# A change to a kernel

A Trainium2 kernel in raw Bass. Each change is traced through the code before it is run; then its result is given, and at the end why.

## The inputs

From the reference program:

~~~python
kernel_name = 'mk_seq_postln_d2_jaxref_r4_781a82'
~~~

The reference program's inputs, by name, type and shape:

~~~text
L0_attn_x: float32 [8, 512, 256]
L0_attn_in_proj_w: float32 [1024, 256]
L0_attn_conv_w: float32 [512, 1, 4]
L0_attn_conv_b: float32 [512]
L0_attn_x_proj_w: float32 [257, 512]
L0_attn_dt_proj_w: float32 [512, 1]
L0_attn_dt_proj_b: float32 [512]
L0_attn_A_log: float32 [1, 128]
L0_attn_norm_w: float32 [512]
L0_attn_out_proj_w: float32 [256, 512]
L0_ffn_w1_w: float32 [1024, 256]
L0_ffn_w1_s: float32 [1024]
L0_ffn_w2_w: float32 [1024, 256]
L0_ffn_w2_s: float32 [1024]
L0_ffn_h1_w: float32 [1024, 1024]
L0_ffn_h1_s: float32 [1024]
L0_ffn_h2_w: float32 [1024, 1024]
L0_ffn_h2_s: float32 [1024]
L0_ffn_w3_w: float32 [256, 1024]
L0_ffn_w3_s: float32 [256]
L1_attn_w_qkv: float32 [768, 256]
L1_attn_w_swiglu: float32 [512, 256]
L1_attn_w_out: float32 [256, 256]
L1_ffn_gate_w: float32 [256, 8]
L1_ffn_fc_w: float32 [8, 256, 1024]
L1_ffn_proj_w: float32 [8, 1024, 256]
~~~

## The kernel

This version passes the check below. Parts that the changes do not touch are left out, as marked.

~~~python
from contextlib import ExitStack
import concourse.bass as bass
from concourse import mybir
import numpy as np
F32 = mybir.dt.float32
BF16 = mybir.dt.bfloat16
U32 = mybir.dt.uint32
ALU = mybir.AluOpType
ACT = mybir.ActivationFunctionType
P = 128
BATCH, SEQ, DIM = 8, 512, 256
INNER = 512
STATE = 128
TAPS = 4
HID = 1024
EXPERTS = 8
TT = SEQ // P
KD = DIM // P
KI = INNER // P
KH = HID // P
PARTS = 3
BLK = 32
BANK = 512
LN_EPS = 1e-5
RMS_EPS = 1.1920929e-07
FIRST = 1
def hold(eng, passed):
    eng.sem_inc(passed, 1)
def project_phase(nc, bank, d):
    with ExitStack() as ctx:
        def sb(name, shape, dt=F32):
            return ctx.enter_context(nc.sbuf_tensor(name, shape, dt))
        counts = []
        def sem(name):
            counts.append(ctx.enter_context(nc.semaphore(name)))
            return counts[-1]
        def dma_sem(name):
            return ctx.enter_context(nc.semaphore(name))
# ... lines 39 to 88 left out
        def _(sp):
            for q in counts:
                sp.sem_inc(q, FIRST)
            for dst, src in ((wx, "wxT"), (wbc, "wbcT"), (cw, "conv_w"), (cb, "conv_b"),
                             (dtw, "dt_w"), (dtb, "dt_b"), (ident, "ident")):
                sp.dma_start(dst[:], d[src]).then_inc(w_in, 16)
            with sp.Fori(0, BATCH // 2) as pair:
                for h in range(2):
                    s = pair * 2 + h
                    for c in range(2):
                        sp.wait_ge(bc_cp, FIRST + s * 2 + c + 1)
                        sp.dma_start(d["BC"][s * 2 + c], bc[:, c]).then_inc(bc_out, 16)
                    for i in range(TT):
                        n = s * TT + i
                        sp.wait_ge(hi_ok, FIRST + n * 2 + 2)
                        sp.wait_ge(mid_ok, FIRST + n * 2 + 2)
                        sp.wait_ge(lo_ok, FIRST + n * 2 + 2)
                        for v in range(2):
                            for c in range(PARTS):
                                sp.dma_start(d["STEP"][v, c, n],
                                             part[:, i % 2, v, c]).then_inc(part_out, 16)
                        if i == 0:
                            sp.wait_ge(bc_out, 16 * 2 * (s + 1))
                            sp.sem_inc(bc_free, 1)
                        sp.wait_ge(part_out, 16 * 2 * PARTS * (n + 1))
                        sp.sem_inc(part_free, 1)
        @block.gpsimd
        def _(pool):
            with pool.Fori(0, BATCH // 2) as pair:
                for h in range(2):
                    s = pair * 2 + h
                    pool.wait_ge(xi_ps, FIRST + s * KI)
                    pool.dma_start(xT[:, h], d["xT"][s]).then_inc(x_in, 16)
        @block.tensor
        def _(pe):
            pe.wait_ge(w_in, 16 * 7)
            with pe.Fori(0, BATCH // 2) as pair:
                for h in range(2):
                    s = pair * 2 + h
                    pe.wait_ge(x_in, 16 * (s + 1))
                    pe.wait_ge(val_ok, FIRST + s * 2 * TT)
                    for e in range(KI):
                        for k in range(KD):
                            mm = pe.matmul(bank[:, e], wx[:, k, e * P:(e + 1) * P], xT[:, h, k],
                                           start=(k == 0), stop=(k == KD - 1))
                        mm.then_inc(xi_ps, 1)
                    pe.wait_ge(xc_ok, FIRST + (s + 1) * KI)
                    pe.wait_ge(bc_cp, FIRST + s * 2)
                    for c in range(2):
                        for k in range(KI):
                            mm = pe.matmul(bank[:, 4 + c], wbc[:, k, 1 + c * STATE:1 + (c + 1) * STATE],
                                           xc[:, k], start=(k == 0), stop=(k == KI - 1))
                        mm.then_inc(bc_ps, 1)
                    pe.wait_ge(r_cp, FIRST + s)
                    for i in range(TT):
                        for k in range(KI):
                            mm = pe.matmul(bank[:, 6, i:i + 1], xc[:, k, i * P:(i + 1) * P], wbc[:, k, 0:1],
                                           start=(k == 0), stop=(k == KI - 1))
                    mm.then_inc(r_ps, 1)
                    pe.wait_ge(xi_cp, FIRST + (s + 1) * KI)
                    for i in range(TT):
                        for k in range(KI):
                            mm = pe.transpose(bank[:, i, k * P:(k + 1) * P], xc[:, k, i * P:(i + 1) * P],
                                              ident[:])
                        mm.then_inc(u_ps, 1)
        @block.scalar
        def _(act):
            with act.Fori(0, BATCH // 2) as pair:
                for h in range(2):
                    s = pair * 2 + h
                    act.wait_ge(pad0, FIRST + 1)
                    act.wait_ge(tap, FIRST + s * KI * TAPS)
                    for e in range(KI):
                        act.wait_ge(xi_ps, FIRST + s * KI + e + 1)
                        act.activation(xpad[:, e, TAPS - 1:], bank[:, e], ACT.Copy).then_inc(xi_cp, 1)
                    act.wait_ge(u_ps, FIRST + s * TT)
                    for e in range(KI):
                        act.wait_ge(tap, FIRST + (s * KI + e + 1) * TAPS)
                        act.activation(xc[:, e], conv[:, e], ACT.Silu).then_inc(xc_ok, 1)
                    act.wait_ge(bc_free, FIRST + s)
                    for c in range(2):
                        act.wait_ge(bc_ps, FIRST + s * 2 + c + 1)
                        act.activation(bc[:, c], bank[:, 4 + c], ACT.Copy).then_inc(bc_cp, 1)
                    for i in range(TT):
                        n, j = s * TT + i, i % 2
                        act.wait_ge(pre_ok, FIRST + n + 1)
                        act.activation(mag[:, j], pre[:, j], ACT.Abs).then_inc(abs_ok, 1)
                        act.wait_ge(abs_ok, FIRST + n + 1)
                        act.activation(mag[:, j], mag[:, j], ACT.Exp, scale=-1.0).then_inc(exp_ok, 1)
                        act.wait_ge(one_ok, FIRST + n + 1)
                        act.activation(lnw[:, j], one[:, j], ACT.Ln).then_inc(ln_ok, 1)
                        act.wait_ge(part_free, FIRST + n)
                        for v in range(2):
                            act.wait_ge(val_ok, FIRST + n * 2 + v + 1)
                            act.activation(part[:, j, v, 0], val[:, j, v], ACT.Copy).then_inc(hi_ok, 1)
                        for v in range(2):
                            act.wait_ge(rest_ok, FIRST + n * 2 + v + 1)
                            act.activation(part[:, j, v, 1], rest[:, j, v], ACT.Copy).then_inc(mid_ok, 1)
        @block.vector
        def _(dve):
            dve.memset(xpad[:, :, 0:TAPS - 1], 0.0).then_inc(pad0, 1)
            dve.wait_ge(w_in, 16 * 7)
            dve.wait_ge(pad0, FIRST + 1)
            with dve.Fori(0, BATCH // 2) as pair:
                for h in range(2):
                    s = pair * 2 + h
                    dve.wait_ge(xc_ok, FIRST + s * KI)
                    for e in range(KI):
                        dve.wait_ge(xi_cp, FIRST + s * KI + e + 1)
                        for t in range(TAPS):
                            at = (s * KI + e) * TAPS + t
                            if t == 0:
                                dve.tensor_scalar(conv[:, e], xpad[:, e, 0:SEQ], cw[:, e, 0:1], cb[:, e:e + 1],
                                                  ALU.mult, ALU.add).then_inc(tap, 1)
                            else:
                                dve.wait_ge(tap, FIRST + at)
                                dve.scalar_tensor_tensor(out=conv[:, e], in0=xpad[:, e, t:t + SEQ],
                                                         scalar=cw[:, e, t:t + 1], in1=conv[:, e],
                                                         op0=ALU.mult, op1=ALU.add).then_inc(tap, 1)
                    dve.wait_ge(r_ps, FIRST + s + 1)
                    dve.tensor_copy(r[:, :], bank[:, 6, 0:TT]).then_inc(r_cp, 1)
                    dve.wait_ge(r_cp, FIRST + s + 1)
                    for i in range(TT):
                        n, j = s * TT + i, i % 2
                        dve.scalar_tensor_tensor(out=pre[:, j], in0=dtw[:], scalar=r[:, i:i + 1], in1=dtb[:],
                                                 op0=ALU.mult, op1=ALU.add).then_inc(pre_ok, 1)
                        dve.wait_ge(exp_ok, FIRST + n + 1)
                        dve.tensor_scalar(one[:, j], mag[:, j], 1.0, None, ALU.add).then_inc(one_ok, 1)
                        dve.wait_ge(one_ok, FIRST + n + 1)
                        dve.wait_ge(ln_ok, FIRST + n + 1)
                        dve.scalar_tensor_tensor(out=mag[:, j], in0=one[:, j], scalar=-1.0, in1=mag[:, j],
                                                 op0=ALU.add, op1=ALU.subtract).then_inc(err_ok, 1)
                        dve.wait_ge(err_ok, FIRST + n + 1)
                        dve.tensor_tensor(lnw[:, j], lnw[:, j], mag[:, j], ALU.subtract).then_inc(log_ok, 1)
                        dve.wait_ge(log_ok, FIRST + n + 1)
                        dve.wait_ge(hi_ok, FIRST + n * 2)
                        dve.scalar_tensor_tensor(out=val[:, j, 0], in0=pre[:, j], scalar=0.0, in1=lnw[:, j],
                                                 op0=ALU.max, op1=ALU.add).then_inc(val_ok, 1)
                        dve.wait_ge(val_ok, FIRST + n * 2 + 1)
                        dve.wait_ge(u_ps, FIRST + n + 1)
                        dve.tensor_tensor(val[:, j, 1], val[:, j, 0], bank[:, i], ALU.mult).then_inc(val_ok, 1)
                        for v in range(2):
                            dve.wait_ge(hi_ok, FIRST + n * 2 + v + 1)
                            dve.wait_ge(val_ok, FIRST + n * 2 + v + 1)
                            dve.tensor_tensor(rest[:, j, v], val[:, j, v], part[:, j, v, 0],
                                              ALU.subtract).then_inc(rest_ok, 1)
                        for v in range(2):
                            dve.wait_ge(mid_ok, FIRST + n * 2 + v + 1)
                            dve.wait_ge(rest_ok, FIRST + n * 2 + v + 1)
                            dve.tensor_tensor(part[:, j, v, 2], rest[:, j, v], part[:, j, v, 1],
                                              ALU.subtract).then_inc(lo_ok, 1)
LANES = 4
TEAMS = BATCH // LANES
GROUP = 4
CHUNKS = BLK // GROUP
UNITS = LANES * BLK
READS = LANES * CHUNKS
HALVES = 2
TURNS = SEQ // (HALVES * BLK)
POOL_COLS = 352
DT_BANKS, V_BANKS, Y_BANKS = 2, 4, LANES // 2
A_SLOTS = 6
H_SLOTS = 2 * LANES * GROUP
CREDIT = HALVES * UNITS
def scan_phase(nc, bank, d):
    with ExitStack() as ctx:
        def sb(name, shape, dt=F32):
            return ctx.enter_context(nc.sbuf_tensor(name, shape, dt))
        def sem(name):
            return ctx.enter_context(nc.semaphore(name))
        pick = sb("s_pick", [P, BLK, P], BF16)
        a_log = sb("s_a_log", [P, 1])
        a_neg = sb("s_a_neg", [P, 2])
        step = sb("s_step", [P, HALVES, LANES, 2, INNER], BF16)
        bcol = sb("s_bcol", [P, HALVES, LANES, BLK])
        ccol = sb("s_ccol", [P, HALVES, LANES, BLK])
        cdiag = sb("s_cdiag", [P, HALVES, LANES, GROUP, CHUNKS, 32])
        decay = sb("s_decay", [P, A_SLOTS, INNER])
        kept = sb("s_kept", [P, LANES, INNER])
        h = sb("s_h", [P, H_SLOTS, INNER])
        y = sb("s_y", [P, Y_BANKS, INNER])
        w_in = sem("s_w_in")
        zeroed = sem("s_zeroed")
        a_ok = sem("s_a_ok")
        in_blk = [sem(f"s_in_blk{k}") for k in range(HALVES)]
        diag_ok = sem("s_diag_ok")
        dt_ps = sem("s_dt_ps")
        v_ps = sem("s_v_ps")
        decay_ok = sem("s_decay_ok")
        pool_kept = sem("s_pool_kept")
        dve_kept = sem("s_dve_kept")
        h_ok = sem("s_h_ok")
        h_zero = sem("s_h_zero")
        read_ok = sem("s_read_ok")
        y_cp = sem("s_y_cp")
        y_out = sem("s_y_out")
        passed = sem("s_passed")
        sp_passed = sem("s_sp_passed")
        block = ctx.enter_context(nc.Block())
        DT0, V0, Y0 = 0, DT_BANKS, DT_BANKS + V_BANKS
        IN_ONE = LANES * (2 * PARTS + 2) * 16
        def turns(team, it):
            return team * TURNS + it
        @block.sync
        def _(sp):
            sp.dma_start(pick[:], d["pick"]).then_inc(w_in, 16)
            sp.dma_start(a_log[:], d["A_log"]).then_inc(w_in, 16)
            with sp.Fori(0, TEAMS) as team:
                with sp.Fori(0, TURNS) as it:
                    n = turns(team, it)
                    for k in range(HALVES):
                        sp.wait_ge(h_ok, n * (HALVES * UNITS) + CREDIT + (k + 1 - HALVES) * UNITS)
                        hold(sp, sp_passed)
                        sp.wait_ge(diag_ok, n * (HALVES * LANES) + CREDIT + (k + 1 - HALVES) * LANES)
                        hold(sp, sp_passed)
                        for b in range(LANES):
                            s = team * LANES + b
                            for v in range(2):
                                for c in range(PARTS):
                                    sp.dma_start(step[c * BLK:(c + 1) * BLK, k, b, v],
                                                 d["STEP_BLK"][v, c, s * (SEQ // BLK) + it * HALVES + k]
                                                 ).then_inc(in_blk[k], 16)
                            for c, dst in ((0, bcol), (1, ccol)):
                                sp.dma_start(dst[:, k, b],
                                             d["BC"][s * 2 + c, :, bass.ds((it * HALVES + k) * BLK, BLK)]
                                             ).then_inc(in_blk[k], 16)
        @block.tensor
        def _(pe):
            pe.sem_inc(read_ok, CREDIT)
            pe.wait_ge(w_in, 32)
            pe.wait_ge(zeroed, 2)
            with pe.Fori(0, TEAMS) as team:
                with pe.Fori(0, TURNS) as it:
                    n = turns(team, it)
                    u0 = n * (HALVES * UNITS)
                    def read_out(g, b):
                        k, c = g // CHUNKS, g % CHUNKS
                        pe.wait_ge(h_ok, u0 + CREDIT + (g + 1) * GROUP * LANES - LANES + b + 1)
                        if c == 0:
                            pe.wait_ge(diag_ok, (n * HALVES + k) * LANES + CREDIT + b + 1)
                        if c == 0 and b % 2 == 0:
                            pe.wait_ge(y_cp, (n * HALVES + k) * Y_BANKS + CREDIT + b // 2 + 1 - Y_BANKS)
                        for q in range(GROUP):
                            slot = ((g * GROUP + q) * LANES + b) % H_SLOTS
                            mm = pe.matmul(bank[q * 32:(q + 1) * 32, Y0 + b // 2], cdiag[:, k, b, q, c],
                                           h[:, slot], start=(c == 0 and b % 2 == 0),
                                           stop=(c == CHUNKS - 1 and b % 2 == 1))
                        mm.then_inc(read_ok, 1)
                    for k in range(HALVES):
                        pe.wait_ge(in_blk[k], (n + 1) * IN_ONE)
                        for t in range(BLK):
                            for b in range(LANES):
                                u = k * UNITS + LANES * t + b
                                pe.wait_ge(decay_ok, u0 + CREDIT + u + 1 - DT_BANKS)
                                pe.matmul(bank[:, DT0 + u % DT_BANKS], pick[:, t], step[:, k, b, 0],
                                          start=True, stop=True).then_inc(dt_ps, 1)
                                pe.wait_ge(h_ok, u0 + CREDIT + u + 1 - V_BANKS)
                                pe.matmul(bank[:, V0 + u % V_BANKS], pick[:, t], step[:, k, b, 1],
                                          start=True, stop=True).then_inc(v_ps, 1)
                            g = k * CHUNKS + t // GROUP
                            if g:
                                read_out(g - 1, t % GROUP)
                    for b in range(LANES):
                        read_out(HALVES * CHUNKS - 1, b)
        @block.scalar
        def _(act):
            act.sem_inc(decay_ok, CREDIT)
            act.sem_inc(y_cp, CREDIT)
            act.dma_start(a_neg[:, 0:1], d["A_log"]).then_inc(y_out, 16)
            act.wait_ge(y_out, 16)
            act.wait_ge(w_in, 32)
            act.activation(a_neg[:, 0:1], a_log[:], ACT.Exp).then_inc(a_ok, 1)
            act.wait_ge(a_ok, 1)
            act.activation(a_neg[:, 1:2], a_neg[:, 0:1], ACT.Copy, scale=-1.0).then_inc(a_ok, 1)
            act.wait_ge(a_ok, 2)
            with act.Fori(0, TEAMS) as team:
                with act.Fori(0, TURNS) as it:
                    n = turns(team, it)
                    u0 = n * (HALVES * UNITS)
                    def y_copy(k, j):
                        act.wait_ge(read_ok, (n * HALVES + k + 1) * READS + CREDIT - (LANES - 2 * j - 2))
                        at = (n * HALVES + k) * Y_BANKS + j
                        act.wait_ge(y_out, 16 + 16 * GROUP * 2 * at)
                        act.activation(y[:, j], bank[:, Y0 + j], ACT.Copy).then_inc(y_cp, 1)
                        act.wait_ge(y_cp, at + CREDIT + 1)
                        for b in range(2 * j, 2 * j + 2):
                            s = team * LANES + b
                            for q in range(GROUP):
                                row = q * 32 + b % 2 * CHUNKS
                                act.dma_start(d["Y_BLK"][s * (SEQ // BLK) + it * HALVES + k, q],
                                              y[row:row + CHUNKS, j]).then_inc(y_out, 16)
                    for u in range(HALVES * UNITS):
                        act.wait_ge(dt_ps, u0 + u + 1)
                        act.wait_ge(pool_kept, u0 + CREDIT + u + 1 - A_SLOTS)
                        act.wait_ge(dve_kept, u0 + CREDIT + u + 1 - A_SLOTS)
                        act.activation(decay[:, u % A_SLOTS], bank[:, DT0 + u % DT_BANKS], ACT.Exp,
                                       scale=a_neg[:, 1:2]).then_inc(decay_ok, 1)
                        k, late = u // UNITS, u % UNITS
                        if k and late in (12, 19):
                            y_copy(k - 1, late // 19)
                    for j in range(Y_BANKS):
                        y_copy(HALVES - 1, j)
            act.wait_ge(y_out, 16 + 16 * GROUP * BATCH * (SEQ // BLK))
        def kept_waits(eng, team, u0, u):
            eng.wait_ge(decay_ok, u0 + CREDIT + u + 1)
            eng.wait_ge(h_ok, u0 + CREDIT + u + 1 - LANES)
            if u < LANES:
                eng.wait_ge(h_zero, (team + 1) * LANES)
        @block.gpsimd
        def _(pool):
            pool.memset(step[PARTS * BLK:], 0.0).then_inc(zeroed, 1)
            pool.sem_inc(pool_kept, CREDIT)
            pool.sem_inc(diag_ok, CREDIT)
            with pool.Fori(0, TEAMS) as team:
                with pool.Fori(0, TURNS) as it:
                    n = turns(team, it)
                    u0 = n * (HALVES * UNITS)
                    def diagonals(k):
                        pool.wait_ge(in_blk[k], (n + 1) * IN_ONE)
                        pool.wait_ge(zeroed, 2)
                        pool.wait_ge(read_ok, (n * HALVES + k + 1 - HALVES) * READS + CREDIT)
                        for b in range(LANES):
                            flat = cdiag[:, k, b].rearrange("p q c m -> p q (c m)")
                            first = b % 2 * CHUNKS
                            hold(pool, passed)
                            pool.tensor_copy(flat[:, :, first:first + 33 * (CHUNKS - 1) + 1:33],
                                             ccol[:, k, b].rearrange("p (c q) -> p q c", q=GROUP)
                                             ).then_inc(diag_ok, 1)
                    for u in range(HALVES * UNITS):
                        if u % UNITS == LANES:
                            diagonals(u // UNITS)
                        kept_waits(pool, team, u0, u)
                        pool.tensor_tensor(kept[:, u % LANES, 0:POOL_COLS], decay[:, u % A_SLOTS, 0:POOL_COLS],
                                           h[:, (u - LANES) % H_SLOTS, 0:POOL_COLS], ALU.mult).then_inc(pool_kept, 1)
        @block.vector
        def _(dve):
            dve.memset(cdiag[:], 0.0).then_inc(zeroed, 1)
            dve.sem_inc(dve_kept, CREDIT)
            dve.sem_inc(h_ok, CREDIT)
            with dve.Fori(0, TEAMS) as team:
                dve.wait_ge(read_ok, team * (TURNS * HALVES * READS) + CREDIT)
                for b in range(LANES):
                    dve.memset(h[:, H_SLOTS - LANES + b], 0.0).then_inc(h_zero, 1)
                with dve.Fori(0, TURNS) as it:
                    n = turns(team, it)
                    u0 = n * (HALVES * UNITS)
                    def keep(u):
                        kept_waits(dve, team, u0, u)
                        dve.tensor_tensor(kept[:, u % LANES, POOL_COLS:], decay[:, u % A_SLOTS, POOL_COLS:],
                                          h[:, (u - LANES) % H_SLOTS, POOL_COLS:], ALU.mult).then_inc(dve_kept, 1)
                    keep(0)
                    for u in range(HALVES * UNITS):
                        k, t, b = u // UNITS, u % UNITS // LANES, u % LANES
                        if u + 1 < HALVES * UNITS:
                            keep(u + 1)
                        dve.wait_ge(pool_kept, u0 + CREDIT + u + 1)
                        dve.wait_ge(dve_kept, u0 + CREDIT + u + 1)
                        dve.wait_ge(v_ps, u0 + u + 1)
                        if u % (GROUP * LANES) == b:
                            dve.wait_ge(read_ok, n * (HALVES * READS) + CREDIT
                                        + (u // (GROUP * LANES) - 2) * LANES + b + 1)
                        if u % UNITS == 0:
                            dve.wait_ge(in_blk[k], (n + 1) * IN_ONE)
                        dve.scalar_tensor_tensor(out=h[:, u % H_SLOTS], in0=bank[:, V0 + u % V_BANKS],
                                                 scalar=bcol[:, k, b, t:t + 1], in1=kept[:, b],
                                                 op0=ALU.mult, op1=ALU.add).then_inc(h_ok, 1)
def mix_phase(nc, bank, d, out):
    with ExitStack() as ctx:
        def sb(name, shape, dt=F32):
            return ctx.enter_context(nc.sbuf_tensor(name, shape, dt))
        def sem(name):
            return ctx.enter_context(nc.semaphore(name))
        names = {"wz": [P, KD, INNER], "wo": [P, KI, DIM], "w1": [P, KD, HID], "w2": [P, KD, HID],
                 "h1": [P, KH, HID], "h2": [P, KH, HID], "w3": [P, KH, DIM], "qkv": [P, KD, 3 * DIM],
                 "swi": [P, KD, 2 * DIM], "wout": [P, KD, DIM], "gate": [P, KD, EXPERTS],
                 "s1": [P, KH], "s2": [P, KH], "sh1": [P, KH], "sh2": [P, KH], "s3": [P, DIM],
                 "norm_w": [P, INNER], "ident": [P, P], "lane": [P, EXPERTS]}
        w = {k: sb("m_" + k, shape) for k, shape in names.items()}
        fc = sb("m_fc", [P, 2, KD, HID])
        pj = sb("m_pj", [P, 2, KH, DIM])
        xT = sb("m_xT", [P, KD, SEQ])
        x = sb("m_x", [P, TT, DIM])
        xn = sb("m_xn", [P, TT, DIM])
        cT = sb("m_cT", [P, KD, SEQ])
        ha = sb("m_ha", [P, KH, SEQ])
        hb = sb("m_hb", [P, KH, SEQ])
        st = sb("m_st", [P, TT, 6])
        mv = sb("m_mv", [P, TT, 2])
# ... lines 477 to 487 left out
        def S(name):
            if name not in sems:
                sems[name] = sem("m_" + name)
            return sems[name]
        DMA_SEMS = "w_in y_in x_in xT_in fc_in pj_in out_dma".split()
        all_sems = """w_in const_ok y_in x_in xT_in z_ps z_ok sq rs_ln rs_ok g1 g_ok gT_ps gT_ok o_ps
            pre st_ok mv_ok ln_l ln_ok lnx xt_ps xt_a xt_v gate_ps up_ps silu_ok hid_ok h1_ps h1_ok h2_ps h2_ok
            w3_ps w3_s xsq xrs_l xrs_ok xr_c xr_ok xnT_ps xnT_a xnT_v qk_ps v_ps qk_sq qk_l qk_rs qk_n qkT_ps eq_ok ew_ok kv_ok
            one_ok cw_ok ckv_ok d1_ok den_ok rec_ok yc_ok uv_ps sg_ok hh_ok at_ps lg_ps top_l nmx_ok ex_ok top_e ix_ok ixf_ok
            sel0_ok sel_ok gsum grec gw_ok fc_in pj_in fc_ps fc_ok pj_ps acc out_ok out_dma passed sp_passed""".split()
        for n in all_sems:
            S(n)
        yt, sz, gT = ha[:, 0:KI], ha[:, KI:], hb[:, 0:KI]
        NW = len(names)
        @block.sync
        def _(sp):
            for name, q in sems.items():
                if name not in DMA_SEMS:
                    sp.sem_inc(q, FIRST)
            for k in names:
                sp.dma_start(w[k][:], d[k]).then_inc(S("w_in"), 16)
            with sp.Fori(0, BATCH) as s:
                sp.wait_ge(S("fc_ok"), FIRST + s * EXPERTS * KH)
                hold(sp, S("sp_passed"))
                sp.wait_ge(S("pj_ps"), FIRST + s * EXPERTS * TT)
                hold(sp, S("sp_passed"))
                sp.dma_start(yt, d["Y_TILES"][s]).then_inc(S("y_in"), 16)
                sp.wait_ge(S("out_ok"), FIRST + s)
                hold(sp, S("sp_passed"))
                sp.dma_start(x[:], d["x_tiles"][s]).then_inc(S("x_in"), 16)
                for e in range(EXPERTS):
                    sp.wait_ge(S("fc_ps"), FIRST + (s * EXPERTS + e) * KH + 2 * KH - 2 * KH)
                    hold(sp, S("sp_passed"))
                    sp.dma_start(fc[:, e % 2], d["fc"][e]).then_inc(S("fc_in"), 16)
                    sp.wait_ge(S("pj_ps"), FIRST + (s * EXPERTS + e) * TT)
                    hold(sp, S("sp_passed"))
                    sp.dma_start(pj[:, e % 2], d["pj"][e]).then_inc(S("pj_in"), 16)
                sp.wait_ge(S("lnx"), FIRST + (s + 1) * 4 * TT)
                hold(sp, S("sp_passed"))
                sp.dma_start(out[s], xn[:]).then_inc(S("out_dma"), 16)
                sp.wait_ge(S("out_dma"), 16 * (s + 1))
                sp.sem_inc(S("out_ok"), 1)
        @block.gpsimd
        def _(pool):
            pool.memset(eps_ln, LN_EPS).then_inc(S("const_ok"), 1)
            pool.memset(eps_rms, RMS_EPS).then_inc(S("const_ok"), 1)
            with pool.Fori(0, BATCH) as s:
                pool.wait_ge(S("z_ps"), FIRST + s * TT)
                pool.dma_start(xT[:], d["xT"][s]).then_inc(S("xT_in"), 16)
        @block.tensor
        def _(pe):
            pe.wait_ge(S("w_in"), 16 * NW)
            def product(dst, lhs, rhs, n):
                for k in range(n):
                    mm = pe.matmul(dst, lhs(k), rhs(k), start=(k == 0), stop=(k == n - 1))
                return mm
            def turn(s, which, src_sem, src_n, first_bank, free):
                for i in range(TT):
                    pe.wait_ge(src_sem, FIRST + src_n + i + 1)
                    if i == 0:
                        for f, n in free:
                            pe.wait_ge(f, FIRST + n)
                    for k in range(KD):
                        mm = pe.transpose(bank[:, first_bank + k, i * P:(i + 1) * P],
                                          xn[:, i, k * P:(k + 1) * P], w["ident"][:])
                mm.then_inc(S(which), 1)
            with pe.Fori(0, BATCH) as s:
                pe.wait_ge(S("xT_in"), 16 * (s + 1))
                pe.wait_ge(S("lnx"), FIRST + s * 4 * TT)
# ... lines 557 to 559 left out
                for i in range(TT):
                    pe.wait_ge(S("g_ok"), FIRST + s * TT + i + 1)
                    for k in range(KI):
                        mm = pe.transpose(bank[:, 4 + i, k * P:(k + 1) * P], yt[:, i, k * P:(k + 1) * P],
                                          w["ident"][:])
                    mm.then_inc(S("gT_ps"), 1)
                for i in range(TT):
                    pe.wait_ge(S("gT_ok"), FIRST + s * TT + i + 1)
# ... lines 568 to 612 left out
                for c in range(2 * KD):
                    for i in range(TT):
                        mm = pe.transpose(bank[:, c, i * P:(i + 1) * P], ha[:, i, c * P:(c + 1) * P], w["ident"][:])
                    mm.then_inc(S("qkT_ps"), 1)
                pe.wait_ge(S("yc_ok"), FIRST + (s + 1) * KD)
                for f in range(2 * KD):
# ... lines 619 to 627 left out
                for i in range(TT):
                    mm = product(bank[:, 4, i * EXPERTS:(i + 1) * EXPERTS], lambda k: cT[:, k, i * P:(i + 1) * P],
                                 lambda k: w["gate"][:, k], KD)
                mm.then_inc(S("lg_ps"), 1)
                def up(e):
                    pe.wait_ge(S("fc_in"), 16 * (s * EXPERTS + e + 1))
                    for j in range(KH):
                        n = (s * EXPERTS + e) * KH + j
                        if e or j >= 4:
                            pe.wait_ge(S("fc_ok"), FIRST + n - 3)
                        product(bank[:, j % 4], lambda k: fc[:, e % 2, k, j * P:(j + 1) * P], lambda k: cT[:, k], KD
                                ).then_inc(S("fc_ps"), 1)
                def down(e):
                    hid = (ha, hb)[e % 2]
                    pe.wait_ge(S("pj_in"), 16 * (s * EXPERTS + e + 1))
                    pe.wait_ge(S("fc_ok"), FIRST + (s * EXPERTS + e + 1) * KH)
                    for i in range(TT):
                        if e:
                            pe.wait_ge(S("acc"), FIRST + (s * (EXPERTS - 1) + e - 1) * TT + i + 1)
                        elif i == 0:
                            pe.wait_ge(S("gw_ok"), FIRST + (s + 1) * TT)
                        product(bank[:, 4 + i, 0:DIM], lambda k: hid[:, k, i * P:(i + 1) * P],
                                lambda k: pj[:, e % 2, k], KH).then_inc(S("pj_ps"), 1)
                up(0)
                for e in range(EXPERTS):
                    if e + 1 < EXPERTS:
                        up(e + 1)
                    down(e)
        @block.scalar
        def _(act):
            act.wait_ge(S("w_in"), 16 * NW)
            act.wait_ge(S("const_ok"), FIRST + 2)
            def inverse_root(dst, src, scale, eps, ln_sem, ok_sem, n):
                act.activation(dst, src, ACT.Ln, bias=eps, scale=scale).then_inc(ln_sem, 1)
                act.wait_ge(ln_sem, FIRST + n + 1)
                act.activation(dst, dst, ACT.Exp, scale=-0.5).then_inc(ok_sem, 1)
            def norm(s, m):
                act.wait_ge(S("mv_ok"), FIRST + (s * 4 + m + 1) * TT)
                inverse_root(sm[:, 0:TT], mv[:, :, 1], 1.0, eps_ln, S("ln_l"), S("ln_ok"), s * 4 + m)
            with act.Fori(0, BATCH) as s:
                act.wait_ge(S("y_in"), 16 * (s + 1))
                act.wait_ge(S("pj_ps"), FIRST + s * EXPERTS * TT)
                for i in range(TT):
                    act.activation(hb[:, KI + i], yt[:, i], ACT.Square, accum_out=sm[:, 8 + i:9 + i]
                                   ).then_inc(S("sq"), 1)
                act.wait_ge(S("sq"), FIRST + (s + 1) * TT)
                inverse_root(sm[:, 12:16], sm[:, 8:12], 1.0 / INNER, eps_rms, S("rs_ln"), S("rs_ok"), s)
                for i in range(TT):
                    act.wait_ge(S("z_ps"), FIRST + s * TT + i + 1)
                    act.activation(sz[:, i], bank[:, i], ACT.Silu).then_inc(S("z_ok"), 1)
                for i in range(TT):
                    act.wait_ge(S("gT_ps"), FIRST + s * TT + i + 1)
                    act.activation(gT[:, :, i * P:(i + 1) * P],
                                   bank[:, 4 + i].rearrange("p (k t) -> p k t", k=KI), ACT.Copy
                                   ).then_inc(S("gT_ok"), 1)
                norm(s, 0)
                act.wait_ge(S("xt_ps"), FIRST + 2 * s + 1)
                act.activation(cT[:, 0], bank[:, 4], ACT.Copy).then_inc(S("xt_a"), 1)
                for j in range(KH):
                    act.wait_ge(S("gate_ps"), FIRST + s * KH + j + 1)
# ... lines 688 to 706 left out
                act.wait_ge(S("xnT_ps"), FIRST + s + 1)
                act.activation(cT[:, 0], bank[:, 0], ACT.Copy).then_inc(S("xnT_a"), 1)
                for i in range(TT):
                    act.wait_ge(S("qk_ps"), FIRST + s * TT + i + 1)
# ... lines 711 to 724 left out
                act.wait_ge(S("xt_ps"), FIRST + 2 * s + 2)
                act.activation(cT[:, 0], bank[:, 0], ACT.Copy).then_inc(S("xt_a"), 1)
                act.wait_ge(S("nmx_ok"), FIRST + s + 1)
                for i in range(TT):
                    act.activation(ex[:, i], bank[:, 4, i * EXPERTS:(i + 1) * EXPERTS], ACT.Exp,
                                   bias=sm[:, 40 + i:41 + i]).then_inc(S("ex_ok"), 1)
                for e in range(EXPERTS):
                    hid = (ha, hb)[e % 2]
                    for j in range(KH):
                        act.wait_ge(S("fc_ps"), FIRST + (s * EXPERTS + e) * KH + j + 1)
                        if j == 0 and e >= 2:
                            act.wait_ge(S("pj_ps"), FIRST + (s * EXPERTS + e - 1) * TT)
                        elif j == 0:
# ... lines 738 to 741 left out
        def _(dve):
# ... lines 743 to 757 left out
            with dve.Fori(0, BATCH) as s:
# ... lines 759 to 763 left out
                for i in range(TT):
                    dve.wait_ge(S("g1"), FIRST + s * TT + i + 1)
                    dve.tensor_tensor(yt[:, i], yt[:, i], w["norm_w"][:], ALU.mult).then_inc(S("g_ok"), 1)
                dve.wait_ge(S("x_in"), 16 * (s + 1))
                for i in range(TT):
# ... lines 769 to 866 left out
                    for i in range(TT):
                        n = (s * EXPERTS + e) * TT + i
                        dve.wait_ge(S("pj_ps"), FIRST + n + 1)
                        if e:
                            dve.wait_ge(S("acc"), FIRST + (s * (EXPERTS - 1) + e - 1) * TT + i + 1)
                        dve.scalar_tensor_tensor(out=x[:, i], in0=bank[:, 4 + i, 0:DIM],
                                                 scalar=gw[:, i, e:e + 1], in1=x[:, i] if e else xn[:, i],
                                                 op0=ALU.mult, op1=ALU.add
                                                 ).then_inc(S("acc" if e < EXPERTS - 1 else "pre"), 1)
                norm(s, 3, x)
def block_kernel(nc, d, out):
    with ExitStack() as ctx:
        bank = ctx.enter_context(nc.psum_tensor("bank", [P, 8, BANK], F32))
        step = nc.dram_tensor("step_parts", (2 * PARTS * BATCH * SEQ, INNER), BF16, kind="Internal").ap()
        bcm = nc.dram_tensor("b_and_c", (BATCH * 2 * STATE, SEQ), F32, kind="Internal").ap()
        y = nc.dram_tensor("y_scan", (BATCH * SEQ, INNER), F32, kind="Internal").ap()
        d = dict(d)
        d["STEP"] = step.rearrange("(v c n p) d -> v c n p d", v=2, c=PARTS, p=P)
        d["STEP_BLK"] = step.rearrange("(v c n p) d -> v c n p d", v=2, c=PARTS, p=BLK)
        d["BC"] = bcm.rearrange("(n p) t -> n p t", p=P)
        d["Y_BLK"] = y.rearrange("(n c q) d -> n q c d", c=BLK // GROUP, q=GROUP)
        d["Y_TILES"] = y.rearrange("(s i p) d -> s p i d", i=TT, p=P)
        project_phase(nc, bank, d)
        scan_phase(nc, bank, d)
        mix_phase(nc, bank, d, out)
def kernel(**inputs):
    import concourse.bacc as _bacc
    from concourse.bass_utils import run_bass_kernel_spmd as _run
    g = {k: np.asarray(v) for k, v in inputs.items()}
    def tall(a):
        return a.reshape(a.shape[0] // P, P, -1).transpose(1, 0, 2)
    def row(a):
        return np.broadcast_to(a.reshape(1, -1), (P, a.size))
    def col(a):
        return a.reshape(-1, P).T
    x = g["L0_attn_x"]
    w_in = g["L0_attn_in_proj_w"]
    xp = g["L0_attn_x_proj_w"]
    pick = np.zeros((P, BLK, P), np.float32)
    for c in range(PARTS):
        for t in range(BLK):
            pick[c * BLK + t, t] = 1.0
    arrays = {
        "xT": x.transpose(0, 2, 1).reshape(BATCH, KD, P, SEQ).transpose(0, 2, 1, 3),
        "x_tiles": x.reshape(BATCH, TT, P, DIM).transpose(0, 2, 1, 3),
        "wxT": tall(w_in[:INNER].T), "wz": tall(w_in[INNER:].T), "wbcT": tall(xp.T),
        "conv_w": tall(g["L0_attn_conv_w"][:, 0]), "conv_b": col(g["L0_attn_conv_b"]),
        "dt_w": row(g["L0_attn_dt_proj_w"]), "dt_b": row(g["L0_attn_dt_proj_b"]),
        "A_log": g["L0_attn_A_log"].T, "norm_w": row(g["L0_attn_norm_w"]),
        "wo": tall(g["L0_attn_out_proj_w"].T),
        "w1": tall(g["L0_ffn_w1_w"].T), "w2": tall(g["L0_ffn_w2_w"].T),
        "h1": tall(g["L0_ffn_h1_w"].T), "h2": tall(g["L0_ffn_h2_w"].T), "w3": tall(g["L0_ffn_w3_w"].T),
        "s1": col(g["L0_ffn_w1_s"]), "s2": col(g["L0_ffn_w2_s"]), "sh1": col(g["L0_ffn_h1_s"]),
        "sh2": col(g["L0_ffn_h2_s"]), "s3": row(g["L0_ffn_w3_s"]),
        "qkv": tall(g["L1_attn_w_qkv"].T), "swi": tall(g["L1_attn_w_swiglu"].T),
        "wout": tall(g["L1_attn_w_out"].T), "gate": tall(g["L1_ffn_gate_w"]),
        "fc": np.stack([tall(a) for a in g["L1_ffn_fc_w"]]), "pj": np.stack([tall(a) for a in g["L1_ffn_proj_w"]]),
        "ident": np.eye(P, dtype=np.float32),
        "lane": row(np.arange(EXPERTS, dtype=np.float32)),
        "pick": pick.astype(mybir.dt.np(BF16)),
    }
    nc = _bacc.Bacc("TRN2", target_bir_lowering=False, num_devices=1)
    d, feed = {}, {}
    for k, a in arrays.items():
        a = np.ascontiguousarray(a)
        feed[f"in_{k}"] = a
        d[k] = nc.dram_tensor(f"in_{k}", a.shape, mybir.dt.from_np(a.dtype), kind="ExternalInput").ap()
    out = nc.dram_tensor("out", (BATCH, P, TT, DIM), F32, kind="ExternalOutput").ap()
    block_kernel(nc, d, out)
    r = _run(nc, [feed], core_ids=[0]).results[0]["out"]
    return np.ascontiguousarray(np.asarray(r).transpose(0, 2, 1, 3)).reshape(BATCH, SEQ, DIM)
~~~

## The check

Each version is built for the chip and then run in the instruction-level simulator with its race detector on. The run must end, and the outputs must be finite and agree with the reference within bounds. A version can fail by a data race, a semaphore race, a deadlock, NaN or inf, wrong values, a read of memory that it has not written, or a refusal by the build. The simulator fills memory that was never written with NaN and refuses most reads of bytes that still belong to an earlier tile.

## Change 1, to the kernel above

~~~diff
--- before.py
+++ after.py
@@ -247,9 +247,12 @@
 TURNS = SEQ // (HALVES * BLK)
 POOL_COLS = 352
 DT_BANKS, V_BANKS, Y_BANKS = 2, 4, LANES // 2
-A_SLOTS = 6
+A_SLOTS = 8
 H_SLOTS = 2 * LANES * GROUP
 CREDIT = HALVES * UNITS
+STORES = Y_BANKS * GROUP
+COPY_AT = (12, 19)
+STORE_AT = tuple(range(24, 24 + 12 * STORES, 12))
 def scan_phase(nc, bank, d):
     with ExitStack() as ctx:
         def sb(name, shape, dt=F32):
@@ -314,26 +317,30 @@
                                              ).then_inc(in_blk[k], 16)
         @block.tensor
         def _(pe):
-            pe.sem_inc(read_ok, CREDIT)
+            pe.sem_inc(read_ok, CREDIT - LANES)
             pe.wait_ge(w_in, 32)
-            pe.wait_ge(zeroed, 2)
+            pe.wait_ge(zeroed, 3)
+            for j in range(Y_BANKS):
+                for q in range(GROUP):
+                    pe.matmul(bank[q * 32:(q + 1) * 32, Y0 + j], cdiag[:, 0, 0, q, 0], h[:, 0],
+                              start=True, stop=False)
+            def read_out(n, g, b):
+                k, c = g // CHUNKS % HALVES, g % CHUNKS
+                pe.wait_ge(h_ok, n * (HALVES * UNITS) + CREDIT + (g + 1) * GROUP * LANES - LANES + b + 1)
+                if c == 0:
+                    pe.wait_ge(diag_ok, (n * HALVES + k) * LANES + CREDIT + b + 1)
+                if c == 0 and b % 2 == 0:
+                    pe.wait_ge(y_cp, (n * HALVES + k) * Y_BANKS + CREDIT + b // 2 + 1)
+                for q in range(GROUP):
+                    slot = ((g * GROUP + q) * LANES + b) % H_SLOTS
+                    mm = pe.matmul(bank[q * 32:(q + 1) * 32, Y0 + b // 2], cdiag[:, k, b, q, c],
+                                   h[:, slot], start=(c == 0 and b % 2 == 0),
+                                   stop=(c == CHUNKS - 1 and b % 2 == 1))
+                mm.then_inc(read_ok, 1)
             with pe.Fori(0, TEAMS) as team:
                 with pe.Fori(0, TURNS) as it:
                     n = turns(team, it)
                     u0 = n * (HALVES * UNITS)
-                    def read_out(g, b):
-                        k, c = g // CHUNKS, g % CHUNKS
-                        pe.wait_ge(h_ok, u0 + CREDIT + (g + 1) * GROUP * LANES - LANES + b + 1)
-                        if c == 0:
-                            pe.wait_ge(diag_ok, (n * HALVES + k) * LANES + CREDIT + b + 1)
-                        if c == 0 and b % 2 == 0:
-                            pe.wait_ge(y_cp, (n * HALVES + k) * Y_BANKS + CREDIT + b // 2 + 1 - Y_BANKS)
-                        for q in range(GROUP):
-                            slot = ((g * GROUP + q) * LANES + b) % H_SLOTS
-                            mm = pe.matmul(bank[q * 32:(q + 1) * 32, Y0 + b // 2], cdiag[:, k, b, q, c],
-                                           h[:, slot], start=(c == 0 and b % 2 == 0),
-                                           stop=(c == CHUNKS - 1 and b % 2 == 1))
-                        mm.then_inc(read_ok, 1)
                     for k in range(HALVES):
                         pe.wait_ge(in_blk[k], (n + 1) * IN_ONE)
                         for t in range(BLK):
@@ -347,9 +354,12 @@
                                           start=True, stop=True).then_inc(v_ps, 1)
                             g = k * CHUNKS + t // GROUP
                             if g:
-                                read_out(g - 1, t % GROUP)
-                    for b in range(LANES):
-                        read_out(HALVES * CHUNKS - 1, b)
+                                read_out(n, g - 1, t % GROUP)
+                            elif t == 0:
+                                for b in range(LANES):
+                                    read_out(n, -1, b)
+            for b in range(LANES):
+                read_out(TEAMS * TURNS, -1, b)
         @block.scalar
         def _(act):
             act.sem_inc(decay_ok, CREDIT)
@@ -361,22 +371,18 @@
             act.wait_ge(a_ok, 1)
             act.activation(a_neg[:, 1:2], a_neg[:, 0:1], ACT.Copy, scale=-1.0).then_inc(a_ok, 1)
             act.wait_ge(a_ok, 2)
+            def y_copy(m, j):
+                act.wait_ge(read_ok, m * READS + CREDIT - (LANES - 2 * j - 2))
+                act.wait_ge(y_out, m * (STORES * 16) + 16)
+                act.activation(y[:, j], bank[:, Y0 + j], ACT.Copy).then_inc(y_cp, 1)
+            def y_store(m, i):
+                j, q = i // GROUP, i % GROUP
+                act.wait_ge(y_cp, m * Y_BANKS + CREDIT + j + 1)
+                act.dma_start(d["Y_BLK"][m, j, q], y[q * 32:q * 32 + 2 * CHUNKS, j]).then_inc(y_out, 16)
             with act.Fori(0, TEAMS) as team:
                 with act.Fori(0, TURNS) as it:
                     n = turns(team, it)
                     u0 = n * (HALVES * UNITS)
-                    def y_copy(k, j):
-                        act.wait_ge(read_ok, (n * HALVES + k + 1) * READS + CREDIT - (LANES - 2 * j - 2))
-                        at = (n * HALVES + k) * Y_BANKS + j
-                        act.wait_ge(y_out, 16 + 16 * GROUP * 2 * at)
-                        act.activation(y[:, j], bank[:, Y0 + j], ACT.Copy).then_inc(y_cp, 1)
-                        act.wait_ge(y_cp, at + CREDIT + 1)
-                        for b in range(2 * j, 2 * j + 2):
-                            s = team * LANES + b
-                            for q in range(GROUP):
-                                row = q * 32 + b % 2 * CHUNKS
-                                act.dma_start(d["Y_BLK"][s * (SEQ // BLK) + it * HALVES + k, q],
-                                              y[row:row + CHUNKS, j]).then_inc(y_out, 16)
                     for u in range(HALVES * UNITS):
                         act.wait_ge(dt_ps, u0 + u + 1)
                         act.wait_ge(pool_kept, u0 + CREDIT + u + 1 - A_SLOTS)
@@ -384,11 +390,16 @@
                         act.activation(decay[:, u % A_SLOTS], bank[:, DT0 + u % DT_BANKS], ACT.Exp,
                                        scale=a_neg[:, 1:2]).then_inc(decay_ok, 1)
                         k, late = u // UNITS, u % UNITS
-                        if k and late in (12, 19):
-                            y_copy(k - 1, late // 19)
-                    for j in range(Y_BANKS):
-                        y_copy(HALVES - 1, j)
-            act.wait_ge(y_out, 16 + 16 * GROUP * BATCH * (SEQ // BLK))
+                        if late in COPY_AT:
+                            y_copy(n * HALVES + k, COPY_AT.index(late))
+                        if late in STORE_AT:
+                            y_store(n * HALVES + k, STORE_AT.index(late))
+            last = TEAMS * TURNS * HALVES
+            for j in range(Y_BANKS):
+                y_copy(last, j)
+            for i in range(STORES):
+                y_store(last, i)
+            act.wait_ge(y_out, 16 + (last + 1) * STORES * 16)
         def kept_waits(eng, team, u0, u):
             eng.wait_ge(decay_ok, u0 + CREDIT + u + 1)
             eng.wait_ge(h_ok, u0 + CREDIT + u + 1 - LANES)
@@ -405,7 +416,7 @@
                     u0 = n * (HALVES * UNITS)
                     def diagonals(k):
                         pool.wait_ge(in_blk[k], (n + 1) * IN_ONE)
-                        pool.wait_ge(zeroed, 2)
+                        pool.wait_ge(zeroed, 3)
                         pool.wait_ge(read_ok, (n * HALVES + k + 1 - HALVES) * READS + CREDIT)
                         for b in range(LANES):
                             flat = cdiag[:, k, b].rearrange("p q c m -> p q (c m)")
@@ -423,6 +434,7 @@
         @block.vector
         def _(dve):
             dve.memset(cdiag[:], 0.0).then_inc(zeroed, 1)
+            dve.memset(h[:], 0.0).then_inc(zeroed, 1)
             dve.sem_inc(dve_kept, CREDIT)
             dve.sem_inc(h_ok, CREDIT)
             with dve.Fori(0, TEAMS) as team:
@@ -506,12 +518,14 @@
                     sp.sem_inc(q, FIRST)
             for k in names:
                 sp.dma_start(w[k][:], d[k]).then_inc(S("w_in"), 16)
-            with sp.Fori(0, BATCH) as s:
+            with sp.Fori(0, TEAMS) as team, sp.Fori(0, LANES) as b:
+                s = team * LANES + b
                 sp.wait_ge(S("fc_ok"), FIRST + s * EXPERTS * KH)
                 hold(sp, S("sp_passed"))
                 sp.wait_ge(S("pj_ps"), FIRST + s * EXPERTS * TT)
                 hold(sp, S("sp_passed"))
-                sp.dma_start(yt, d["Y_TILES"][s]).then_inc(S("y_in"), 16)
+                for k in range(P // BLK):
+                    sp.dma_start(yt[k * BLK:(k + 1) * BLK], d["Y_SEQ"][team, b, k]).then_inc(S("y_in"), 16)
                 sp.wait_ge(S("out_ok"), FIRST + s)
                 hold(sp, S("sp_passed"))
                 sp.dma_start(x[:], d["x_tiles"][s]).then_inc(S("x_in"), 16)
@@ -665,7 +679,7 @@
                 act.wait_ge(S("mv_ok"), FIRST + (s * 4 + m + 1) * TT)
                 inverse_root(sm[:, 0:TT], mv[:, :, 1], 1.0, eps_ln, S("ln_l"), S("ln_ok"), s * 4 + m)
             with act.Fori(0, BATCH) as s:
-                act.wait_ge(S("y_in"), 16 * (s + 1))
+                act.wait_ge(S("y_in"), 16 * (P // BLK) * (s + 1))
                 act.wait_ge(S("pj_ps"), FIRST + s * EXPERTS * TT)
                 for i in range(TT):
                     act.activation(hb[:, KI + i], yt[:, i], ACT.Square, accum_out=sm[:, 8 + i:9 + i]
@@ -879,13 +893,14 @@
         bank = ctx.enter_context(nc.psum_tensor("bank", [P, 8, BANK], F32))
         step = nc.dram_tensor("step_parts", (2 * PARTS * BATCH * SEQ, INNER), BF16, kind="Internal").ap()
         bcm = nc.dram_tensor("b_and_c", (BATCH * 2 * STATE, SEQ), F32, kind="Internal").ap()
-        y = nc.dram_tensor("y_scan", (BATCH * SEQ, INNER), F32, kind="Internal").ap()
+        y = nc.dram_tensor("y_scan", (LANES * BLK + BATCH * SEQ, INNER), F32, kind="Internal").ap()
         d = dict(d)
         d["STEP"] = step.rearrange("(v c n p) d -> v c n p d", v=2, c=PARTS, p=P)
         d["STEP_BLK"] = step.rearrange("(v c n p) d -> v c n p d", v=2, c=PARTS, p=BLK)
         d["BC"] = bcm.rearrange("(n p) t -> n p t", p=P)
-        d["Y_BLK"] = y.rearrange("(n c q) d -> n q c d", c=BLK // GROUP, q=GROUP)
-        d["Y_TILES"] = y.rearrange("(s i p) d -> s p i d", i=TT, p=P)
+        d["Y_BLK"] = y.rearrange("(m j r q) d -> m j q r d", j=Y_BANKS, r=2 * CHUNKS, q=GROUP)
+        d["Y_SEQ"] = y[LANES * BLK:].rearrange("(g i k b r) d -> g b k r i d", g=TEAMS, k=P // BLK,
+                                               b=LANES, r=BLK)
         project_phase(nc, bank, d)
         scan_phase(nc, bank, d)
         mix_phase(nc, bank, d, out)
~~~

### Trace

1. Hunks, in order.
   - Constants: `A_SLOTS` 6 to 8; new `STORES` = 8, `COPY_AT` = (12, 19), `STORE_AT` = 24, 36, ..., 108.
   - PE: `read_ok` starts at 252, `zeroed` wait is 3, eight opening matmuls go into banks 6 and 7, and `read_out` takes `n`. Its `y_cp` target rises by `Y_BANKS`. Group -1 is read at t == 0, with a tail after the loops.
   - ACT: `y_copy(m, j)` and `y_store(m, i)` run one block late; the end-of-turn copies go; the final wait changes.
   - Pool: `zeroed` wait is 3.
   - DVE: memset of all `h`.
   - Mix SP: nested loops, four `yt` DMAs per sample. Mix ACT: `y_in` target.
   - DRAM: `y` gains 128 rows; `Y_BLK` is reshaped and `Y_SEQ` replaces `Y_TILES`.

2. Space. Scan SBUF bytes per partition: pick 8192, step 16384, bcol and ccol 2048, cdiag 32768, decay 16384, kept 8192, h 65536, y 4096, plus small scalars: about 153600. The limit is about 208 KiB, so it fits.

3. Opening matmuls. They read `cdiag[:, 0, 0, q, 0]` and `h[:, 0]`. `zeroed` reaches 3 from the Pool memset of `step` and the two DVE memsets, each attached to its memset, so both operands are written. Does Pool's `diagonals(0)` overwrite `cdiag` during these reads? Its own read wait is (0+1-2)*32+256 = 224, below 252, and does not block. But it stands at u == 4, behind Pool's u = 0 waits. Those need `decay_ok` 257, hence `dt_ps` 1, from a PE matmul behind the opening ones. The Trainium skill states that matmuls start and complete in program order. The reads are finished.

4. First dummy reads, n = 0, g = -1. k = -1 % 2 = 1 and c = 7; slots are 16+4q+b, i.e. 16 to 31, all zeroed. The h wait is 253+b, at most 256, met by DVE's `sem_inc`. `cdiag[:, 1]` is still zero: `diagonals(1)` waits for `read_ok` 256. The counter goes 252 to 256. DVE's h_zero memsets wait for 256, so they cannot hit slots 28..31 under PE, and the two `h` memsets on DVE are ordered through `zeroed` and `read_ok`.

5. Could this start lock up? PE must issue u = 0..3 first. u = 3 needs `decay_ok` 258 and `h_ok` 256. ACT's decays 0 and 1 need kept counts 249 and 250, already credited. PE therefore reaches the reads without any state update, DVE gets 256, and h_zero follows. The start closes.

6. PSUM flags. The opening matmuls use `start=True` in four quadrants of both banks. The dummy reads accumulate zero products onto zeros, and b = 1 and b = 3 stop the groups. All 128 partitions by 512 columns of each bank are written before the m = 0 copy, so no stale or NaN word enters. Real blocks restart with b = 0 or 2 at c = 0.

7. `y_copy` against PE. At m = 0 it needs 254 for j = 0 and 256 for j = 1. In the k = 1 half PE issues reads of group 7 after t = 0..3: b = 1 after unit 7 and b = 3 after unit 15. ACT waits behind decays 12 and 19; PE's unit 15 needs decay 13, which ACT issues after the first copy. For k = 0 all four come after unit 3. The next block's c = 0, b = 0 read follows unit 19 and waits for 2m+257; PE reaching unit 19 already required decay 17, behind copy 0. b = 2 follows unit 27, behind decay 25 and hence copy 1. No cycle, and no bank is copied while PE writes it.

8. Reuse of `y`. `y_copy(m, j)` waits for 16+128m, which is all eight stores of every earlier m. The stores begin at late 24, after both copies. Each store waits for 2m+257+j, its own copy. Last: m = 32 waits for 4112, then final 16+33*128 = 4240. Exact totals, so partial DMA counts cannot satisfy them.

9. Removed end-of-turn synchronisation: does turn overlap break a ring? Decay: 256 % 8 = 0, and ACT waits for both kept halves of u-8. With 6 slots the ring did not continue across a turn, but the removed copies covered that; with 8 it does continue. DT banks 2, V banks 4, kept 4 and H slots 32 all divide 256. H group G waits for reads of G-2; G = 1 waits for 253+b over the turn base, exactly group -1. `diagonals(0)` waits through block 2n-2, `diagonals(1)` through 2n-1, which PE issues at t == 0.

10. Middle and last trips. Each turn gives 4+60 = 64 reads. After team 0 the counter is 252+512 = 764; DVE at team 1 needs 768. PE's first four units there depend on `in_blk[0]`, on finished h and on decays with finished kept, and group -1 then supplies 4. After 16 turns: 252+1024 = 1276, tail gives 1280; copy 32 needs 1278 and 1280. The tail's last h target is 4352 = 256+4096. SP reloads still wait for `h_ok` and `diag_ok`, which cover PE, DVE and Pool users of each half.

11. Store addressing. Diagonal index 33c+8(b%2) gives output row r = 8(b%2)+c in quadrant q. `Y_BLK` has 2*16*4 = 128 rows per m, and 4224/128 = 33 entries, so m = 32 is legal. Row 64j+4r+q equals 32b+4c+q = 32b+t. Source `y[q*32:q*32+16, j]` is 16 by 512, matching. Block m holds scan block m-1; m = 0 fills only the 128 spare rows.

12. Load addressing. After the spare rows, g, i, k, b, r are 2*4*4*4*32 = 4096 rows. Block 4i+k gives time 128i+32k+r, which is tile i, partition 32k+r. Each source is [32, 4, 512], as is `yt[k*32:(k+1)*32]`. s = 4*team+b runs 0..7. Four DMAs post 64 per sample, and ACT waits for 64(s+1). The DVE lines ahead of `g1` are left out (partly left out: kernel), so whether one waits on `y_in` itself is not decided here.

13. Weighing. No printed counter, ring, operand or address fails. The riskiest new access is the group -1 read of `h` across a turn or team edge; it is closed by DVE's `read_ok` waits (768 at team 1, 253+b at G = 1). The forecast is a pass, with residual doubt on unprinted mix lines.

Verdict before the run: it passes the check (chance of passing: 87 in 100).

### Result

The version passed the check.

## Why change 1 passed

A near version failed with a data race:

~~~text
RaceCondition: Single-core race (core 0)
WRITE(s_decay) without proper synchronization with prior op READ(s_decay) which is Pool instruction #275, but this WRITE is only synchronized with Pool instructions through #274.
Prior Instruction I-7427 :  PL TensorTensor wait:S[s_h_ok]>=R[Pool_tmp_7403] out=[dt.float32@s_kept_set:[[2048, 128], [1, 352]]] in=[dt.float32@s_decay_set:[[3072, 128], [1, 352]], dt.float32@s_h_set+12288:[[16384, 128], [1, 352]]] op=AluOpType.mult  update:S[s_pool_kept]++1
[cut]
~~~

From that version to this one:

~~~diff
--- before.py
+++ after.py
@@ -248,5 +248,5 @@
 POOL_COLS = 352
 DT_BANKS, V_BANKS, Y_BANKS = 2, 4, LANES // 2
-A_SLOTS = 6
+A_SLOTS = 8
 H_SLOTS = 2 * LANES * GROUP
 CREDIT = HALVES * UNITS
~~~

The riskiest place is the decay ring at a turn edge. ACT writes `decay[:, u % A_SLOTS]` after `pool_kept` and `dve_kept` reach `u0 + CREDIT + u + 1 - A_SLOTS`, while `u` restarts at 0 every `HALVES * UNITS` = 256 units. The rule comes from the code: this wait guards the reused slot only if `A_SLOTS` divides 256.

With 8 slots, unit 0 reuses slot 0, last read by unit 248, and the wait covers exactly that unit. With 6, unit 252 used slot 0, but the wait covers only units through 250. PE adds one: `dt_ps` for unit 0 follows the `v_ps` matmul of unit 255, which waited for `h_ok` of unit 251. Unit 252's Pool read stays unordered.

That matches the message: a write of `s_decay` synchronized through Pool #274 while the read is #275, one short. The first turn edge is the likely place; the message prints no unit number. The two versions differ only in `A_SLOTS`.

The kernel before the change also had 6 slots. There, `y_copy(HALVES - 1, j)` ended each turn on ACT and waited for `read_ok` of all reads. Those follow every `h_ok`, and so every kept product. The change removes those copies, so the ring itself must close.

On a chip. No chip run of this version is shown, and a pass in the simulator leaves that open.

The trace in hindsight. The forecast was right. Step 9 decided it: it asked whether turn overlap breaks a ring, found 256 % 8 = 0, and named both the 6-slot discontinuity and the removed copies that had covered it. That is the near version's race. Step 12 left one point to unprinted DVE lines, whether another wait on `y_in` exists; the pass settles that no such line breaks the check. The pass also agrees with the start-up, `y_out` and row-map counts of steps 5, 8, 10 and 11. Step 13 ranked the group -1 read of `h` as riskiest rather than the decay ring, though step 9 had closed both.

To carry over. When a change removes an end-of-turn wait so that turns overlap, check for each ring indexed by a counter that restarts each turn that its slot count divides the units per turn, or that another wait covers the slot's real last reader.
